# A change to a kernel

A Trainium2 kernel in Tile. Each change is traced through the code before it is run; then its result is given, and at the end why.

## The inputs

From the reference program:

~~~python
kernel_name = 'mk_adj_preln_d4_adj_128_e6a008'
~~~

The reference program's inputs, by name, type and shape:

~~~text
x: float32 [3327, 128]
adj: float32 [3327, 3327]
L0_gnn_W: float32 [128, 128]
L0_gnn_b: float32 [128]
L1_gnn_Wq: float32 [1024, 128]
L1_gnn_Wk: float32 [1024, 128]
L1_gnn_Wv: float32 [1024, 128]
L1_gnn_Wo: float32 [128, 1024]
L2_gnn_W_msg: float32 [128, 128]
L2_gnn_b_msg: float32 [128]
L2_gnn_W_ih: float32 [384, 128]
L2_gnn_W_hh: float32 [384, 128]
L2_gnn_b_ih: float32 [384]
L2_gnn_b_hh: float32 [384]
L3_gnn_W1: float32 [128, 128]
L3_gnn_b1: float32 [128]
L3_gnn_W2: float32 [128, 128]
L3_gnn_b2: float32 [128]
~~~

## The kernel

This version passes the check below. Parts that the changes do not touch are left out, as marked.

~~~python
from contextlib import ExitStack
import concourse.bass as bass
import concourse.tile as tile
from concourse import bass_isa, mybir
from concourse.masks import make_identity
from concourse._compat import with_exitstack
F32 = mybir.dt.float32
BF16 = mybir.dt.bfloat16
F16 = mybir.dt.float16
U16 = mybir.dt.uint16
I32 = mybir.dt.int32
U32 = mybir.dt.uint32
AF = mybir.ActivationFunctionType
ALU = mybir.AluOpType
AX = mybir.AxisListType
PSUM = bass.MemoryType.PSUM
DRAM = bass.MemoryType.DRAM
P = 128
N = 3327
D = 128
T = 26
NP = P * T
NH = 128
E = 8
EA = E + 1
HL = 2 * E
GP = NP * NH
QW = 476
EPS = 1e-5
ROW_PARTS = ((0, 112, T), (112, P - 1, T), (P - 1, P, T - 1))
SAFE = 60.0
Q_SCALE = 4096.0
K_SCALE = 512.0
S_SCALE = Q_SCALE * K_SCALE
def rows_of(t):
    return P if t < T - 1 else P - 1
def chunks(width, size):
    return [(a, min(size, width - a)) for a in range(0, width, size)]
def quads():
    return [(a, min(4, T - a)) for a in range(0, T, 4)]
def dram(ap, offset, dims):
    return bass.AP(tensor=ap.tensor, offset=ap.offset + offset, ap=dims)
@with_exitstack
# ... lines 44 to 66 left out
):
    nc = tc.nc
    const = ctx.enter_context(tc.tile_pool(name="const", bufs=1))
    dpool = ctx.enter_context(tc.tile_pool(name="dscratch", bufs=1, space=DRAM))
    ctx_at, ctx_st = ExitStack(), ExitStack()
    ident = const.tile([P, P], F32, name="ident")
    two_i = const.tile([P, P], BF16, name="two_i")
    ones = const.tile([P, 1], F32, name="ones")
    nc.vector.memset(ones, 1.0)
    eps_c = const.tile([P, 1], F32, name="eps_c")
    nc.vector.memset(eps_c, EPS)
    tiny_c = const.tile([P, 1], F32, name="tiny_c")
    nc.vector.memset(tiny_c, 1e-10)
    X_CUTS = (0, 2, 6, 12, 19, T)
    def load_x(dst, pieces=None):
        if pieces is None:
            nc.vector.memset(dst[96:P, T - 1, :], 0.0)
        for t0, t1 in list(zip(X_CUTS, X_CUTS[1:]))[pieces or slice(None)]:
            for p0, p1, n in ROW_PARTS if t1 == T else ((0, P, t1),):
                n = min(n, t1) - t0
                nc.sync.dma_start(dst[p0:p1, t0 : t0 + n], dram(x_in, (p0 * T + t0) * D, [[T * D, p1 - p0], [D, n], [1, D]]))
    weights = const
    def load_w(src, shape, name):
        w = weights.tile(shape, F32, name=name)
        nc.gpsimd.dma_start(w, src)
        return w
    deg = const.tile([P, T], F32, name="deg")
    last_row = const.tile([P, 1], F32, name="last_row")
    unsafe = const.tile([P, 1], F32, name="unsafe")
    n_gen = const.tile([P, 1], I32, name="n_gen")
    a_max = const.tile([P, T], F32, name="a_max")
    x_max = const.tile([P, 1], F32, name="x_max")
    q_max = const.tile([P, T], F32, name="q_max")
    k_max = const.tile([P, T], F32, name="k_max")
    low_bits = const.tile([P, T], F32, name="low_bits")
    for m in (a_max, q_max, k_max, low_bits):
        nc.vector.memset(m, 0.0)
    def over_t(small, t0=0, n=T):
        return small[:, t0 : t0 + n].unsqueeze(2).to_broadcast([P, n, D])
    def over_f(row, n):
        return row.unsqueeze(1).to_broadcast([P, n, D])
    def inv_sqrt(pool, src, name, scale=1.0, bias=0.0):
        r = pool.tile([P, T], F32, name=name)
        nc.scalar.activation(r, src, AF.Sqrt, bias=bias, scale=scale)
        nc.vector.reciprocal(r, r)
        return r
    CUTS = (0, T // 6, T // 2, T)
    def in_pieces(f, cuts=CUTS):
        todo = [slice(t0, t1) for t0, t1 in zip(cuts, cuts[1:]) if t1 > t0]
        def done(t):
            while todo and todo[0].stop <= t:
                p = todo.pop(0)
                f(p, p.stop - p.start)
        return done
    def layernorm_relu(pool, then=None, tmp=None):
        h = pool.tile([P, T, D], F32, name="h")
        xc = (tmp or pool).tile([P, T, D], F32, name="ln_xc")
        sq = (tmp or pool).tile([P, T, D], F32, name="ln_sq")
        mean = pool.tile([P, T], F32, name="ln_mean")
        var = pool.tile([P, T], F32, name="ln_var")
        rstd = pool.tile([P, T], F32, name="ln_rstd")
        def piece(p, n):
            nc.vector.tensor_reduce(mean[:, p], xs[:, p], AX.X, ALU.add)
            nc.vector.tensor_scalar_mul(mean[:, p], mean[:, p], 1.0 / D)
            nc.vector.tensor_sub(xc[:, p], xs[:, p], over_t(mean, p.start, n))
            nc.scalar.activation(sq[:, p], xc[:, p], AF.Square)
            nc.vector.tensor_reduce(var[:, p], sq[:, p], AX.X, ALU.add)
            nc.scalar.activation(rstd[:, p], var[:, p], AF.Sqrt, bias=eps_c, scale=1.0 / D)
            nc.vector.reciprocal(rstd[:, p], rstd[:, p])
            nc.vector.scalar_tensor_tensor(h[:, p], xc[:, p], 0.0, over_t(rstd, p.start, n), op0=ALU.max, op1=ALU.mult)
            if then is not None:
                then(h, p, n)
        return h, in_pieces(piece)
    def load_rows(dst, src, t, col0, w):
        def part(p0, p1):
            nc.sync.dma_start(dst[p0:p1, :w], dram(src, (p0 * T + t) * N + col0, [[T * N, p1 - p0], [1, w]]))
        if t < T - 1:
            part(0, P)
        else:
            part(0, 112)
            part(112, P - 1)
    def new_agg(pool):
        agg = pool.tile([P, NP], F32, name="agg")
        nc.vector.memset(agg[:, N:NP], 0.0)
        return agg
    def evacuate(agg, acc, scale=1.0):
        for c, (c0, w) in enumerate(chunks(N, 512)):
            if c % 2:
                nc.scalar.activation(agg[:, c0 : c0 + w], acc[c][:, :w], AF.Copy, scale=scale)
            else:
                nc.vector.tensor_scalar_mul(agg[:, c0 : c0 + w], acc[c][:, :w], scale)
    def adj_matmul(agg, lhs, on_tile=None, pool=None, bufs=3):
        cs = chunks(N, 512)
        with tc.tile_pool(name="adj_ps", bufs=1, space=PSUM) as ps, ExitStack() as own:
            ap = pool or own.enter_context(tc.tile_pool(name="adj_in", bufs=bufs))
            acc = [ps.tile([P, 512], F32, name=f"agg_ps{c}") for c in range(len(cs))]
            for t in range(T):
                kp = rows_of(t)
                a = ap.tile([P, N], F32, name="a")
# ... lines 166 to 171 left out
    def two_parts(pool):
        return [pool.tile([P, T, D], F16, name=f"part{i}") for i in range(2)]
    def split(parts, y, p, engine=None, scale=1.0):
        nc.scalar.activation(parts[0][:, p], y[:, p], AF.Copy, scale=scale)
        if scale == 1.0:
            (engine or nc.vector).tensor_sub(parts[1][:, p], y[:, p], parts[0][:, p])
        else:
            nc.vector.scalar_tensor_tensor(parts[1][:, p], y[:, p], scale, parts[0][:, p], op0=ALU.mult, op1=ALU.subtract)
    def adj_matmul_parts(agg, parts, pool, on_tile=None):
        cs = chunks(N, 512)
        with tc.tile_pool(name="adj_ps", bufs=1, space=PSUM) as ps:
            acc = [ps.tile([P, 512], F32, name=f"agg_ps{c}") for c in range(len(cs))]
            for t in range(T):
                a = pool.tile([P, N], BF16, name="a16")
# ... lines 186 to 198 left out
    def slots(nodes_t):
        return nodes_t.rearrange("f (p t) -> f t p", t=T)
    def transposed(pool, ps, src, name):
        dst = pool.tile([P, NP], F32, name=name)
        for i, (t0, n) in enumerate(quads()):
            tp = ps.tile([P, 4, P], F32, name="tp")
            for j in range(n):
                nc.tensor.transpose(tp[:, j, :], src[:, t0 + j, :], ident)
            if i % 2:
                nc.scalar.copy(slots(dst)[:, t0 : t0 + n, :], tp[:, :n, :])
            else:
                nc.vector.tensor_copy(slots(dst)[:, t0 : t0 + n, :], tp[:, :n, :])
        return dst
    x1d = dpool.tile([P, T, D], F32, name="x1d")
    kf = dpool.tile([EA, GP], F32, name="kf")
    qf = dpool.tile([EA, GP], F32, name="qf")
    kt = dpool.tile([HL, GP], F16, name="kt")
    qt = dpool.tile([HL, GP], F16, name="qt")
    vd = dpool.tile([GP, EA], F32, name="vd")
    ot = dpool.tile([EA, GP], F32, name="ot")
    adj16 = dpool.tile([T, P, N], BF16, name="adj16")
    keyd = dpool.tile([NH // 4, P, NP], F16, name="keyd")
    q_chunks = chunks(N, QW)
    adj_pools = [ctx_at.enter_context(tc.tile_pool(name="at_adj0", bufs=T))]
    a_first = []
    def doubled(pool, a, t, w):
        kp = rows_of(t)
        a2 = pool.tile([P, QW], BF16, name="a2")
        if w % 2:
            nc.gpsimd.memset(a2[:, w : w + 1], 0.0)
        if kp < P:
            nc.gpsimd.memset(a2[96:P], 0.0)
        nc.gpsimd.tensor_scalar(a2[:kp, :w], a, 2.0 * S_SCALE, None, op0=ALU.mult)
        return a2
    degd = dpool.tile([1, NP], F32, name="degd")
    deg_half = const.tile([P, QW], F32, name="deg_half")
    def add_to_sum(a2, c, first=False):
        w = q_chunks[c][1]
        if first:
            nc.gpsimd.tensor_copy(deg_half[:, :w], a2[:, :w])
        else:
            nc.gpsimd.tensor_tensor(deg_half[:, :w], deg_half[:, :w], a2[:, :w], op=ALU.add)
    def store_sum(c, dp, row):
        q0, w = q_chunks[c]
        nc.tensor.matmul(dp[:1, :w], ones, deg_half[:, :w], start=True, stop=True)
        nc.vector.tensor_scalar_mul(row[:1, :w], dp[:1, :w], 0.5 / S_SCALE)
        nc.sync.dma_start(degd[:, q0 : q0 + w], row[:1, :w])
    def node_quad(agg, ps, y, t0, n, scale=1.0):
        mp = ps.tile([P, 4, D], F32, name="mp")
        for j in range(n):
            nc.tensor.matmul(mp[:, j, :], slots(agg)[:, t0 + j, :], w0_s, start=True, stop=True)
        nc.vector.scalar_tensor_tensor(y, mp[:, :n, :], scale, over_f(b0_s, n), op0=ALU.mult, op1=ALU.add)
        nc.scalar.activation(y, y, AF.Silu)
# ... lines 252 to 258 left out
    PART = 4096.0
    X_PART = 512.0
    KEPT = list(range(6, T - 1, 2)) + [T - 3]
    TAIL = KEPT[:4]
    CS = chunks(N, 512)
    SLOT_CS = chunks(N, 512 // T * T)
    def words(a):
        return a.bitcast(BF16).rearrange("p (n two) -> p n two", two=2)
    ctx_0, ctx_kept, ctx_order = ExitStack(), ExitStack(), ExitStack()
    ctx_order.enter_context(tc.manual_schedule(engines=engines))
    pool = ctx_0.enter_context(tc.tile_pool(name="l0", bufs=1))
    ap = ctx_0.enter_context(tc.tile_pool(name="l0_in", bufs=3))
    ps0 = ctx_kept.enter_context(tc.tile_pool(name="l0_ps", bufs=1, space=PSUM))
    def load_a(t):
        a = ap.tile([P, N], F32, name="a")
        load_rows(a, adjT, t, 0, N)
        return a
    def part_products(acc, n, parts, t, a16, cs, last):
        widths = SLOT_CS if cs is SLOT_CS else CS
        kp = rows_of(t)
# ... lines 279 to 288 left out
    def new_acc():
        return [ps0.tile([P, 512], F32, name=f"agg_ps{c}") for c in range(len(CS))]
    def evacuate_chunk(agg, acc, c, engine_is_act):
        c0, w = CS[c]
        if engine_is_act:
            nc.scalar.copy(agg[:, c0 : c0 + w], acc[c][:, :w])
        else:
            nc.vector.tensor_copy(agg[:, c0 : c0 + w], acc[c][:, :w])
    with tc.tile_pool(name="l0_ln", bufs=1) as ln:
        xs = ln.tile([P, T, D], F32, name="xs")
# ... lines 299 to 302 left out
        first_root = ln.tile([P, 1], F32, name="first_root")
        nc.scalar.activation(first_root, eps_c, AF.Sqrt)
        eps_p = const.tile([P, 1], F32, name="eps_p")
        nc.vector.memset(eps_p, EPS / PART**2)
        h = pool.tile([P, T, D], F32, name="h")
        parts = two_parts(pool)
        xc = ln.tile([P, T, D], F32, name="ln_xc")
        sq = ln.tile([P, T, D], F32, name="ln_sq")
        mean, var, rstd = (ln.tile([P, T], F32, name=f"ln_{name}") for name in ("mean", "var", "rstd"))
        cuts = X_CUTS
        def centre(p, n):
            nc.vector.tensor_reduce(mean[:, p], xs[:, p], AX.X, ALU.add)
            nc.vector.tensor_scalar_mul(mean[:, p], mean[:, p], 1.0 / D)
            nc.vector.tensor_sub(xc[:, p], xs[:, p], over_t(mean, p.start, n))
            nc.scalar.activation(sq[:, p], xc[:, p], AF.Square)
        def spread(p, n):
            nc.vector.tensor_reduce(var[:, p], sq[:, p], AX.X, ALU.add)
            nc.scalar.activation(rstd[:, p], var[:, p], AF.Sqrt, bias=eps_p, scale=1.0 / (D * PART**2))
        def scaled(p, n):
            nc.vector.reciprocal(rstd[:, p], rstd[:, p])
            nc.vector.scalar_tensor_tensor(h[:, p], xc[:, p], 0.0, over_t(rstd, p.start, n), op0=ALU.max, op1=ALU.mult)
            nc.scalar.copy(parts[0][:, p], h[:, p])
            (nc.gpsimd if p.start > cuts[1] else nc.vector).tensor_sub(parts[1][:, p], h[:, p], parts[0][:, p])
# ... lines 326 to 331 left out
        def norm_piece(t):
            i = 2 + t // 2
            if i < len(pieces):
                for f in ((centre,), (spread, scaled))[t % 2]:
                    f(*pieces[i])
        right = ctx_st.enter_context(tc.tile_pool(name="l1_keep", bufs=1, side="right"))
        bits = pool.tile([P, N], I32, name="bits")
        acc = new_acc()
        kept = {}
        def first_product(t):
            a = load_a(t)
            part_products(acc, t, parts, t, words(a)[:, :, 1], SLOT_CS, t == T - 1)
            kp = rows_of(t)
            if t:
                nc.vector.tensor_tensor(bits[:kp], bits[:kp], a[:kp].bitcast(I32), op=ALU.bitwise_or)
            else:
                nc.vector.tensor_copy(bits, a.bitcast(I32))
            if t in KEPT:
                kept[t] = kept_pool.tile([P, N], BF16, name="a16")
                nc.scalar.copy(kept[t][:kp], a[:kp])
# ... lines 352 to 358 left out
        nc.gpsimd.affine_select(last_row, ones, pattern=[[0, 1]], compare_op=ALU.is_gt, fill=0.0, base=P - 1, channel_multiplier=-1)
        nc.gpsimd.tensor_scalar(last_row, last_row, -1.0, 1.0, op0=ALU.mult, op1=ALU.add)
    assert KEPT[0] >= 2 * (len(pieces) - 2)
    kept_pool = ctx_kept.enter_context(tc.tile_pool(name="l0_kept", bufs=len(KEPT)))
    for t in range(2 * (len(pieces) - 2), T):
        first_product(t)
    def bit_limits():
        halves = bits.bitcast(U16).rearrange("p (n two) -> p n two", two=2)
        nc.vector.tensor_reduce(low_bits[:, 0:1], halves[:, :, 0], AX.X, ALU.max)
        nc.vector.tensor_scalar(bits, bits, 0x7FFF0000, None, op0=ALU.bitwise_and)
        top = a_max[:, 0:1]
        nc.vector.tensor_reduce(top, halves[:, :, 1], AX.X, ALU.max)
        nc.vector.tensor_scalar(top, top, 0x3FFF, 0.0, op0=ALU.subtract, op1=ALU.max)
        nc.vector.tensor_scalar(top, top, 1000.0, 2.0, op0=ALU.mult, op1=ALU.add)
    agg = pool.tile([P, T, P], F32, name="agg")
# ... lines 374 to 376 left out
        c0, w = SLOT_CS[c]
# ... lines 378 to 382 left out
        for to, ps_in in zip(dst, src):
            nc.vector.tensor_copy(to, ps_in) if c % 2 else nc.scalar.copy(to, ps_in)
    x1 = pool.tile([P, T, D], F32, name="h")
    parts1 = [pool.tile([P, T, D], F16, name=f"part{i}") for i in range(2)]
    def rest_of(q):
        nc.vector.scalar_tensor_tensor(parts1[1][:, q], x1[:, q], X_PART, parts1[0][:, q], op0=ALU.mult, op1=ALU.subtract)
    behind = []
    for i, (t0, n) in enumerate(quads()):
        q = slice(t0, t0 + n)
        mp = ps0.tile([P, 512], F32, name=("mp", "agg_ps6", "agg_ps5")[i % 3])
# ... lines 393 to 402 left out
    x_r = right.tile([P, T, D], F32, name="x_r")
    zero = right.tile([HL, NH], F32, name="zero")
# ... lines 405 to 419 left out
    acc = new_acc()
# ... lines 421 to 443 left out
    y = pool.tile([P, T, D], F32, name="h")
    def mp_rows(c, mp):
        q = slice(4 * c, min(4 * c + 4, T))
        n = q.stop - q.start
        for j in range(n):
            r = q.start + j
            nc.tensor.matmul(mp[:, j, :], agg[:, r * P : (r + 1) * P], w0_s, start=True, stop=True)
        nc.vector.scalar_tensor_tensor(y[:, q], mp[:, :n, :], 1.0 / X_PART, over_f(b0_s, n), op0=ALU.mult, op1=ALU.add)
        nc.scalar.activation(y[:, q], y[:, q], AF.Silu)
        (nc.gpsimd if c else nc.vector).tensor_add(x_r[:, q], x_r[:, q], y[:, q])
    for c in range(len(CS)):
# ... lines 455 to 457 left out
        if c == 2:
            mp_rows(0, ps0.tile([P, 512], F32, name="mp").rearrange("p (n d) -> p n d", d=D))
    ctx_kept.close()
    def even(c):
        w = q_chunks[c][1]
        return w + w % 2
    def exp_of(a2, c):
        e = e_pool.tile([P, QW], F32, name="e")
        nc.scalar.activation(e[:, : even(c)], a2[:, : even(c)], AF.Exp, scale=1.0 / S_SCALE)
        return e
    JW = 12
    WJ = 4 * N // JW
    W4 = -(-WJ // 4)
    SIDES = ((kf, kt), (qf, qt))
    class Parting:
        def __init__(self, g):
            self.g, self.hi, self.lo, self.raw = g, [None] * 2, [None] * 2, [None] * 2
        def rows(self, ap, r):
            return dram(ap, r * GP + 4 * self.g * N, [[GP, E], [WJ, JW], [1, WJ]])
        def load(self, side):
            src = SIDES[side][0]
            self.raw[side] = kq0.tile([E * JW, WJ], F32, name="raw")
            nc.sync.dma_start(self.raw[side], self.rows(src, 0))
        def part(self, side, i):
            if i == 0:
                self.hi[side] = kq0.tile([E * JW, WJ], F16, name="hi")
                self.lo[side] = kq0.tile([E * JW, WJ], F16, name="lo")
            p = slice(i * W4, min((i + 1) * W4, WJ))
            raw, hi = self.raw[side][:, p], self.hi[side][:, p]
            nc.gpsimd.tensor_copy(hi, raw)
            nc.gpsimd.tensor_sub(self.lo[side][:, p], raw, hi)
        def store(self, side):
            dst = SIDES[side][1]
            nc.sync.dma_start(self.rows(dst, 0), self.hi[side])
            nc.sync.dma_start(self.rows(dst, E), self.lo[side])
        def at(self, t):
            for side, t0 in ((0, 6), (1, 16)):
                if t0 <= t < t0 + 4:
                    self.part(side, t - t0)
                if t == t0 + 4:
                    self.store(side)
            if t == 10:
                self.load(1)
    PARTING_TILES = (6, 7, 8, 9, 16, 17, 18, 19)
    def load_keys(g):
        k_in = kq.tile([P, NP], F16, name="k_in")
        nc.gpsimd.memset(k_in[:, N:], 0.0)
        for i in range(4):
            n0 = (4 * g + i) * N
            for j in range(2):
                r = 32 * i + HL * j
                nc.sync.dma_start(k_in[r : r + HL, :N], kt[:, n0 : n0 + N])
        return k_in
    def load_tile_keys(g):
        k = kq.tile([P, NP], F16, name="k_in")
        nc.sync.dma_start(k, keyd[g])
        return k.rearrange("r (t p) -> r t p", p=P)
    def store_tile_keys(n):
        g, t = divmod(2 * n, T)
        nc.sync.dma_start(keyd[g, :, t * P : (t + 2) * P], pairs[n].rearrange("r t p -> r (t p)"))
    def load_values(g):
        v4 = kq.tile([P, 4, T, EA], F32, name="v4")
        for i in range(4):
            n0 = (4 * g + i) * N
            nc.sync.dma_start(
                v4[:, i].rearrange("p t e -> p (t e)"),
                vd[n0 : n0 + NP, :].rearrange("(p t) e -> p (t e)", t=T),
            )
        return v4
    def load_rest(c, g):
        q0, w = q_chunks[c]
        q4 = kq.tile([P, QW], F16, name="q4")
        if w % 2:
            nc.gpsimd.memset(q4[:, w : w + 1], 0.0)
        for i in range(4):
            n0 = (4 * g + i) * N
            for j in range(2):
                r = 32 * i + HL * j
                nc.sync.dma_start(q4[r : r + HL, :w], dram(qt, E * j * GP + n0 + q0, [[0, 2], [GP, E], [1, w]]))
        return q4, load_values(g)
    KEYS_AHEAD = 7
    def key_pair(engine, k_ins, pairs):
        n, t = divmod(2 * len(pairs), T)
        k_in = k_ins[n]
        k = kq0.tile([P, 2, P], F16, name="k", bufs=KEYS_AHEAD + 1)
        src = slots(k_in)[:, t : t + 2, :]
        if engine is nc.vector:
            nc.vector.tensor_reduce(k, src.unsqueeze(3), AX.X, ALU.max)
        else:
            engine.tensor_copy(k, src)
        pairs.append(k)
    def load_projections(pool):
        w_st = pool.tile([D, 3, NH * E], F32, name="w_st")
        for i, w in enumerate((wq, wk, wv)):
            nc.gpsimd.dma_start(w_st[:, i, :], w)
        return w_st
    def store(dst, src, r, kp):
        for p0, p1 in ((0, kp),) if kp == P else ((0, 112), (112, kp)):
            nc.sync.dma_start(dst[r * P + p0 : r * P + p1], src[p0:p1])
    def project_rows(r, lhs, w_st, st, ps, scales=(Q_SCALE * D**-0.5, K_SCALE)):
        kp = rows_of(r)
        for i, (dst, mx) in enumerate(((qf, q_max), (kf, k_max))):
            pp = ps.tile([P, 2, 512], F32, name="pp", bufs=2)
            for c in range(2):
                nc.tensor.matmul(pp[:kp, c, :], lhs, w_st[:, i, c * 512 : c * 512 + 512], start=True, stop=True)
            s = st.tile([P, E * NH], F32, name="qk_st")
# ... lines 564 to 566 left out
        pp = ps.tile([P, 2, 512], F32, name="pp", bufs=2)
        for c in range(2):
            nc.tensor.matmul(pp[:kp, c, :], lhs, w_st[:, 2, c * 512 : c * 512 + 512], start=True, stop=True)
        s = st.tile([P, NH, EA], F32, name="v_st")
# ... lines 571 to 573 left out
    l1, st = (
        ctx_st.enter_context(tc.tile_pool(name=name, bufs=bufs, side="right", reuse_waits="tile"))
        for name, bufs in (("l1", 2), ("l1_st", 4))
    )
    ps = ctx_st.enter_context(tc.tile_pool(name="l1_ps", bufs=2, space=PSUM, reuse_waits="tile"))
    hT4, h4 = {}, {}
    w_st = l1.tile([D, 3, NH * E], F32, name="w_st", bufs=1)
    for i, w in enumerate((wq, wk, wv)):
        nc.sync.dma_start(w_st[:, i, :], w)
    def norm(c, stage):
        q = slice(4 * c, min(4 * c + 4, T))
        n = q.stop - q.start
        if stage == 0:
            mean, var = (l1.tile([P, 4], F32, name=f"ln_{name}") for name in ("mean", "var"))
            xc, sq = (l1.tile([P, 4, D], F32, name=f"ln_{name}") for name in ("xc", "sq"))
# ... lines 589 to 600 left out
        if stage == 2:
            _, h, _ = h4.pop(c)
            tp = ps.tile([P, 4, P], F32, name="tp")
            for j in range(n):
                nc.tensor.transpose(tp[:, j, :], h[:, j, :], ident)
            hT4[c] = l1.tile([P, 4, P], F32, name="hT")
            nc.vector.tensor_copy(hT4[c][:, :n], tp[:, :n])
    def store_x(c):
        q = slice(4 * c, min(4 * c + 4, T))
        nc.sync.dma_start(dram(x1d, q.start * P * D, [[D, P], [P * D, q.stop - q.start], [1, D]]), x_r[:, q])
    def more_rows(c):
        mp_rows(c, ps.tile([P, 4, D], F32, name="mp"))
# ... lines 613 to 616 left out
    def split_rows(dst, src, w, low):
        hi = side.tile([P, NP], F16, name="hi_rows")
        nc.vector.tensor_copy(hi[:, :w], src[:, :w])
        nc.vector.scalar_tensor_tensor(dst[:, :w], hi[:, :w], low, src[:, :w], op0=ALU.mult, op1=ALU.add)
    def load_raw(dst, src, g, w):
        for i in range(4):
            nc.sync.dma_start(dst[32 * i : 32 * i + 32, :w], dram(src, (4 * g + i) * N, [[GP, E], [0, 4], [1, w]]))
# ... lines 624 to 626 left out
    for g in range(2):
        raw = {}
        def keys(g=g, raw=raw):
            raw["k"] = side.tile([P, NP], F32, name="k_raw")
            nc.gpsimd.memset(raw["k"][:, N:], 0.0)
            load_raw(raw["k"], kf, g, N)
        def others(g=g, raw=raw):
            w = q_chunks[0][1]
            raw["q"] = side.tile([P, QW], F32, name="q_raw")
            load_raw(raw["q"], qf, g, w)
            raw["v"] = load_values(g)
        def parted(g=g, raw=raw):
            k_in = kq.tile([P, NP], F16, name="k_in")
            split_rows(k_in, raw["k"], NP, low_k)
            q4 = kq.tile([P, QW], F16, name="q4")
            split_rows(q4, raw["q"], q_chunks[0][1], low_q)
            first.append((q4, raw["v"]))
            k_ins.append(k_in)
# ... lines 645 to 654 left out
    for r in range(T):
# ... lines 656 to 664 left out
        if 3 + r == len(CS):
            ctx_0.close()
            kq = ctx_at.enter_context(tc.tile_pool(name="at_kq", bufs=2))
            e_pool = ctx_at.enter_context(tc.tile_pool(name="at_e", bufs=T // 2 + 1))
            kq0 = ctx_at.enter_context(tc.tile_pool(name="at_kq0", bufs=1))
            side = ctx_st.enter_context(tc.tile_pool(name="l1_side", bufs=1, side="right"))
            low_rows = []
            row = side.tile([P, 1], I32, name="row")
            nc.gpsimd.iota(row, pattern=[[0, 1]], base=0, channel_multiplier=1)
            for bit in (1, 2):
                odd = side.tile([P, 1], I32, name=f"odd{bit}")
                nc.vector.tensor_scalar(odd, row, bit, None, op0=ALU.bitwise_and)
                low = side.tile([P, 1], F32, name=f"low{bit}")
                nc.vector.tensor_scalar(low, odd, -1.0 / bit, None, op0=ALU.mult)
                low_rows.append(low)
            low_k, low_q = low_rows
        if 3 + r >= len(CS):
            while len(early) > n_early * (T - 1 - r) // (T + 3 - len(CS)):
                early.pop(0)()
        if r % 2 and r // 2 < len(CS):
            store_x(r // 2)
        if r == 1:
            store_sum(0, ps.tile([P, 512], F32, name="tp"), l1.tile([1, QW], F32, name="deg_row", bufs=1))
            nc.sync.dma_start(degd[:, N:], ones[:1])
    mx = side.tile([P, 5], F32, name="mx")
    for i, m in enumerate((q_max, k_max, a_max, low_bits, x_max)):
        nc.vector.tensor_reduce(mx[:, i : i + 1], m, AX.X, ALU.max)
    top = side.tile([P, 5], F32, name="mx_top")
    nc.gpsimd.partition_all_reduce(top, mx, P, bass_isa.ReduceOp.max)
    bound = side.tile([P, 1], F32, name="bound")
    nc.vector.tensor_mul(bound, top[:, 0:1], top[:, 1:2])
    nc.vector.tensor_scalar_mul(bound, bound, 1.01 * E / 2 / S_SCALE)
    nc.vector.tensor_add(bound, bound, top[:, 2:3])
    fits = side.tile([P, 6], F32, name="fits")
    for i, (value, limit, op) in enumerate(
        (
            (bound, SAFE / 2, ALU.is_le),
# ... lines 702 to 713 left out
    PAIRS = [2] * (T // 2)
    TRIPLES = [3] * ((T - 2) // 3) + [2]
    assert sum(PAIRS) == sum(TRIPLES) == T
    late_tiles = [sum(TRIPLES[: i + 1]) - 1 for i in range(len(TRIPLES))]
    PAIR_ORDER = "aAWlcW"
    ORDERS = {(3, 0): "aWAWbWBlc", (3, 1): "cWaWAbWlB", (2, 0): "WaWAlc", (2, 1): "WcWalA"}
    PIECES = {"a": (0, (0, 1)), "A": (0, (2, 3)), "b": (1, (0, 1)), "B": (1, (2, 3))}
    n_groups = NH // 4
    adj_pools.append(ctx_at.enter_context(tc.tile_pool(name="at_adj1", bufs=T)))
    with tc.tile_pool(name="at_in", bufs=1) as a_pool, tc.tile_pool(name="at_p", bufs=4) as p_pool, tc.tile_pool(
        name="at_ps", bufs=1, space=PSUM
    ) as ps:
        acc = ps.tile([P, 512], F32, name="acc")
        nc.vector.memset(acc, 0.0)
        def load_adj(c, t):
            q0, w = q_chunks[c]
            a = a_pool.tile([P, QW], F32, name="a_in", bufs=1)
            load_rows(a, adjT, t, q0, w)
            return a, t, w
        def store_adj(c, t, a2):
            q0, w = q_chunks[c]
            nc.sync.dma_start(adj16[t][:, q0 : q0 + w], a2[:, :w])
        class Banks:
            def __init__(self, pool):
                self.pool, self.turn, self.half = pool, 0, None
            def single(self):
                return self.pool.tile([P, 1, 512], F32, name="early", bufs=4), 0
            def pair(self):
                assert self.half is None
                self.turn ^= 1
                return self.pool.tile([P, 2, 512], F32, name=f"early{self.turn}"), 0
            def halves(self):
                if self.half is None:
                    self.half = self.pool.tile([P, 2, 512], F32, name=f"early{self.turn ^ 1}")
                    return self.half, 0
                half, self.half = self.half, None
                self.turn ^= 1
                return half, 1
        class Block:
            first_sum = None
            def __init__(self, c, g, t0, n, i, q4, v4, a_t, e, n_g, keys):
                self.c, self.g, self.t0, self.n, self.n_g, self.keys = c, g, t0, n, n_g, keys
                self.q4, self.v4, self.e = q4, v4, e
                self.a = [a_t[t0 + pos] for pos in range(n)]
                self.we = even(c)
                self.early = p_pool.tile([P, 9, QW], F32, name="p_early")
                self.late = p_pool.tile([P, 3, QW], F32, name="p_late")
                self.left = 4 * (n - 1) + 1
            def product(self, pos, i, sp, stop=True):
                r = slice(32 * i, 32 * i + 32)
                return nc.tensor.matmul(sp[:, : self.we], self.keys(self.t0 + pos)[r], self.q4[r, : self.we], start=True, stop=stop)
            def sums(self, pos, heads, together):
                we, place = self.we, 4 * pos + (heads[0] if pos < self.n - 1 else 0)
                n = len(heads) if together else 1
# ... lines 768 to 784 left out
            def late_ones(self):
                we, pos = self.we, self.n - 1
                late = ps.tile([P, 3, 512], F32, name="late")
                for i in range(3):
                    self.product(pos, i, late[:, i], stop=i >= 3 - self.n_g)
                for i in range(3 - self.n_g):
                    nc.tensor.matmul(late[:, i, :we], two_i, self.a[pos][:, :we], start=False, stop=True)
                nc.scalar.activation(self.late[:, :, :we], late[:, :, :we], AF.Exp, scale=1.0 / S_SCALE)
                g = self.late[:, 3 - self.n_g :, :we]
                nc.gpsimd.tensor_tensor(g, g, self.e[:, :we].unsqueeze(1).to_broadcast([P, self.n_g, we]), op=ALU.mult)
            def weigh(self, pos):
# ... lines 796 to 798 left out
                for i in range(4):
                    if pos < self.n - 1:
                        p = self.early[:, 4 * pos + i]
                    else:
                        p = self.late[:, i] if i < 3 else self.early[:, 4 * pos]
                    nc.tensor.matmul(
                        acc[32 * i : 32 * i + EA, :w],
                        self.v4[:kp, i, t, :],
                        p[:kp, :w],
# ... lines 808 to 810 left out
                if t == T - 1:
                    o4 = a_pool.tile([P, QW], F32, name="o4")
                    nc.vector.tensor_copy(o4[: 96 + EA, :w], acc[: 96 + EA, :w])
                    for i in range(4):
                        n0 = (4 * self.g + i) * N + q0
                        nc.sync.dma_start(ot[:, n0 : n0 + w], o4[32 * i : 32 * i + EA, :w])
        with tc.manual_schedule(engines=engines), ExitStack() as ctx_ps:
            ctx_ps0 = ExitStack()
            banks = Banks(ctx_ps0.enter_context(tc.tile_pool(name="at_ps0", bufs=1, space=PSUM)))
            groups = [(c, g) for c in range(len(q_chunks)) for g in range(n_groups)]
            n_pairs = n_groups * T // 2
            q4, v4 = first[0]
            a_t, a_next = a_first, []
            e_t, e_next = e_first, []
            to_store = [(0, t, a2) for t, a2 in enumerate(a_t)]
            to_sum, to_weigh = [], []
            n_weighed, n_tiles, n_block = 0, 0, 0
# ... lines 828 to 831 left out
            def weigh_next():
                nonlocal n_weighed
                block, pos = to_weigh.pop(0)
                block.weigh(pos)
                n_weighed += 1
            def events(c, g, t, n, a_in):
# ... lines 838 to 841 left out
                if c == 0:
                    if t == 0:
                        part = ahead_part
                    part.at(t)
                    if t == 20 and g + 1 < n_groups:
                        ahead_part = Parting((g + 3) % n_groups)
                        ahead_part.load(0)
# ... lines 849 to 851 left out
                if t == 10 and g == 1 and c:
                    store_sum(c, ps.tile([P, 3, 512], F32, name="late")[:, 0], a_pool.tile([P, QW], F32, name="o4"))
                if t % 2 and n_stored < len(pairs):
                    store_tile_keys(n_stored)
                    n_stored += 1
                if t % 2 and len(pairs) < n_pairs:
                    key_pair(nc.gpsimd if t == 5 else nc.vector, k_ins, pairs)
                if t == 14 and n + 1 < n_groups:
                    k_ins.append(load_keys(groups[n + 1][1]))
                if t == 4 and n_groups <= n < len(groups):
                    k_next = load_tile_keys(groups[n][1])
                if t == 6 and c + 1 < len(q_chunks):
                    for _ in range(min(len(to_store), 1 + T // n_groups)):
                        store_adj(*to_store.pop(0))
# ... lines 866 to 872 left out
            for n, (c, g) in enumerate(groups, 1):
                if n > 1:
                    q4, v4 = coming
                    k_now = k_next
                    if g == 0:
                        a_t, a_next = a_next, []
                        e_t, e_next = e_next, []
                        if c == 1:
                            ctx_ps0.close()
                            banks = Banks(ctx_ps.enter_context(tc.tile_pool(name="at_ps1", bufs=1, space=PSUM, reuse_waits="tile")))
                a_in, t0 = [], 0
                for i, size in enumerate(TRIPLES if c else PAIRS):
# ... lines 885 to 891 left out
                    ahead = 7 if c else 6
                    heads = 0
                    for step in order:
                        if step == "W":
                            if n_tiles + heads / 2 >= n_weighed + ahead:
                                weigh_next()
                        elif step == "l":
                            block.late_ones()
                        else:
                            pos, which = PIECES[step] if step != "c" else (size - 1, (3,))
                            heads += len(which)
                            block.sums(pos, which, c > 0)
                    n_tiles += size
                    n_block += 1
# ... lines 906 to 916 left out
    weights = ctx.enter_context(tc.tile_pool(name="weights", bufs=1))
    xs = weights.tile([P, T, D], F32, name="xs_late")
# ... lines 919 to 929 left out
    b_rz = weights.tile([D, 3], F32, name="b_rz")
    nc.vector.tensor_add(b_rz, b_ih_s, b_hh_s)
    wide = const.tile([P, 1], F32, name="wide")
    def scales(pool, d1):
        d1_in, d1_out = (pool.tile([P, T], F32, name=name) for name in ("d1_in", "d1_out"))
        into4, back4 = (pool.tile([P, 1], F32, name=name) for name in ("into4", "back4"))
        ends = pool.tile([P, 4], F32, name="ends")
        both = pool.tile([P, 2], F32, name="both")
# ... lines 938 to 940 left out
        sq = pool.tile([P, P + D], F32, name="w2_sq")
        nc.vector.memset(sq[:, :P], 1.0)
        nc.scalar.activation(sq[:, P:], w2_s, AF.Square)
        with tc.tile_pool(name="sc_ps", bufs=1, space=PSUM) as ps:
            c2 = ps.tile([P, D], F32, name="c2")
# ... lines 946 to 948 left out
        top = pool.tile([P, 2], F32, name="ends_top")
        nc.scalar.activation(top[:, 1:2], ends[:, 2:3], AF.Sqrt, bias=tiny_c)
        nc.vector.tensor_copy(top[:, 0:1], ends[:, 0:1])
        low = pool.tile([P, 2], F32, name="ends_low")
        nc.vector.tensor_scalar(low[:, 0:1], ends[:, 1:2], -(2.0**5), None, op0=ALU.mult)
        nc.vector.tensor_scalar(low[:, 1:2], ends[:, 3:4], -(2.0**12), None, op0=ALU.mult)
        fit = pool.tile([P, 2], F32, name="ends_fit")
# ... lines 956 to 959 left out
        inv = pool.tile([P, 2], F32, name="ends_inv")
# ... lines 961 to 968 left out
    yd = dpool.tile([NP, D], F32, name="yd")
    nd = dpool.tile([3, NP], BF16, name="nd")
    def tail(general):
        def adj_product(agg, y, parts, on_tile=None):
            if general:
                adj_matmul(agg, y, on_tile and (lambda t, kp, a: on_tile(t)), a_pool)
            else:
                adj_matmul_parts(agg, parts, a_pool, on_tile)
        def split_unless_general(parts, y, p, engine=None, scale=1.0):
            if not general:
                split(parts, y, p, engine, scale)
        with ExitStack() as s:
            pool = s.enter_context(tc.tile_pool(name="l23", bufs=1))
            parts = two_parts(pool)
            def halved(h, p, n):
                split_unless_general(parts, h, p, scale=PART)
            h, done = layernorm_relu(pool, halved)
            with tc.tile_pool(name="lo", bufs=3) as lo, tc.tile_pool(name="lo_ps", bufs=2, space=PSUM) as ps:
                wo_s = lo.tile([NH, E, D], F32, name="wo_s", bufs=1)
                nc.gpsimd.dma_start(wo_s, wo)
                for t in range(T):
                    kp = rows_of(t)
                    o = lo.tile([P, EA, NH], F32, name="o")
# ... lines 992 to 994 left out
                    inv = lo.tile([P, NH], F32, name="inv")
                    nc.vector.reciprocal(inv[:kp], o[:kp, E, :])
                    nc.vector.tensor_mul(o[:kp, :E, :], o[:kp, :E, :], inv[:kp].unsqueeze(1).to_broadcast([kp, E, NH]))
                    oT = lo.tile([NH, E, P], F32, name="oT")
                    for quad in range(2):
                        tp = ps.tile([P, 4, P], F32, name="tp")
                        for j in range(4):
                            nc.tensor.transpose(tp[:, j, :kp], o[:kp, 4 * quad + j, :], ident[:kp, :kp])
                        nc.scalar.copy(oT[:, 4 * quad : 4 * quad + 4, :kp], tp[:, :, :kp])
                    yp = ps.tile([P, D], F32, name="yp")
                    for e in range(E):
# ... lines 1006 to 1008 left out
            if not general:
                nc.sync.dma_start(deg, degd.rearrange("o (p t) -> (o p) t", t=T))
            d1 = inv_sqrt(pool, deg, "d1")
            d1_in, d1_out = d1, d1
            if not general:
                d1_in, d1_out, into4, back4 = scales(pool, d1)
            a_pool = s.enter_context(tc.tile_pool(name="adj_in", bufs=1 if general else 4))
            agg = new_agg(pool)
            hT = pool.tile([P, NP], F32, name="hT")
            left = quads()
            with tc.tile_pool(name="l2_tp", bufs=1, space=PSUM) as tps:
                def transpose_quad(t):
                    if t % 2 and left:
                        t0, n = left.pop(0)
                        tp = tps.tile([P, 4, P], F32, name="tp")
                        for j in range(n):
                            nc.tensor.transpose(tp[:, j, :], h[:, t0 + j, :], ident)
                        nc.vector.tensor_copy(slots(hT)[:, t0 : t0 + n, :], tp[:, :n, :])
# ... lines 1027 to 1029 left out
            yT = pool.tile([P, NP], F32, name="yT")
            with tc.tile_pool(name="l2_w", bufs=2) as wk2, tc.tile_pool(name="l2_ps", bufs=1, space=PSUM) as ps:
                for c0, w in chunks(NP, 512):
                    hc = hT[:, c0 : c0 + w]
                    mp = ps.tile([P, 512], F32, name="mp", bufs=2)
                    nc.tensor.matmul(mp[:, :w], w_msg_s, agg[:, c0 : c0 + w], start=True, stop=True)
                    msg = wk2.tile([P, 512], F32, name="msg")
                    nc.scalar.activation(msg[:, :w], mp[:, :w], AF.Relu, bias=b_msg_s, scale=1.0 if general else 0.5 / PART)
                    gates = []
                    for k in range(2):
                        gp = ps.tile([P, 512], F32, name=f"gp{k}")
                        nc.tensor.matmul(gp[:, :w], w_hh_s[:, k, :], hc, start=True, stop=False)
                        nc.tensor.matmul(gp[:, :w], w_ih_s[:, k, :], msg[:, :w], start=False, stop=True)
                        gate = wk2.tile([P, 512], F32, name=f"gate{k}")
# ... lines 1044 to 1046 left out
                    hn = ps.tile([P, 512], F32, name="hn")
                    nc.tensor.matmul(hn[:, :w], w_hh_s[:, 2, :], hc, start=True, stop=True)
                    inn = ps.tile([P, 512], F32, name="inn")
                    nc.tensor.matmul(inn[:, :w], w_ih_s[:, 2, :], msg[:, :w], start=True, stop=True)
                    n = wk2.tile([P, 512], F32, name="n")
# ... lines 1052 to 1058 left out
                y = pool.tile([P, T, D], F32, name="y")
                def weighted(h, p, n):
                    nc.vector.tensor_mul(y[:, p], h[:, p], over_t(d1_in, p.start, n))
                    split_unless_general(parts, y, p)
                h, done = layernorm_relu(pool, weighted)
                for t0, n in quads():
                    tp = ps.tile([P, 4, P], F32, name="tp", bufs=2)
# ... lines 1066 to 1070 left out
            hT = pool.tile([P, NP], F32, name="hT")
            left, right = quads(), quads()
            h_w2 = []
            with tc.tile_pool(name="l3_hw", bufs=1, space=PSUM) as tps:
                def project_quad(t):
# ... lines 1076 to 1079 left out
                    tp = tps.tile([P, 4, P], F32, name="tp")
# ... lines 1081 to 1085 left out
                    if not h_w2:
                        h_w2.append(pool.tile([P, T, D], F32, name="h"))
# ... lines 1088 to 1094 left out
            z = pool.tile([P, T, D], F32, name="ln_xc")
            zz = pool.tile([P, T, D], F32, name="ln_sq")
            nsq = pool.tile([P, T], F32, name="nsq")
            zT = pool.tile([P, NP], F32, name="hT")
            z2T = pool.tile([P, NP], F32, name="yT")
            n3 = pool.tile([P, 3, T], BF16, name="n3")
            n_rows = pool.tile([P, NP], BF16, name="n_rows")
            one_rows = pool.tile([P, P], BF16, name="one_rows")
            nc.vector.memset(one_rows, 1.0)
            with tc.tile_pool(name="l3_ps", bufs=2, space=PSUM) as ps:
                for t0, n in quads():
                    q = slice(t0, t0 + n)
                    zp = ps.tile([P, 4, D], F32, name="zp")
# ... lines 1108 to 1112 left out
                    tp = ps.tile([P, 4, P], F32, name="tp")
# ... lines 1114 to 1119 left out
            rest = pool.tile([P, 2, T], F32, name="n_rest")
# ... lines 1121 to 1129 left out
            top = pool.tile([P, T, 8], F32, name="top")
            idx = pool.tile([P, T, 8], U32, name="idx")
            near = pool.tile([P, T, 4], F32, name="near")
            sim = pool.tile([P, T, 4], F32, name="sim")
            deg2 = pool.tile([P, T], F32, name="deg2")
            d2 = pool.tile([P, T], F32, name="d2")
            d2_in = d2_out = d2
            if not general:
                d2_in = pool.tile([P, T], F32, name="d2_in")
                d2_out = pool.tile([P, T], F32, name="d2_out")
            y = pool.tile([P, T, D], F32, name="y")
            own = pool.tile([P, T], F32, name="own")
            own_i = pool.tile([P, T], I32, name="own_i")
            nc.gpsimd.iota(own_i, pattern=[[1, T]], base=0, channel_multiplier=T)
            nc.gpsimd.tensor_copy(own, own_i)
            first = pool.tile([P, T], F32, name="first")
# ... lines 1146 to 1163 left out
            with tc.tile_pool(name="l3_dps", bufs=2, space=PSUM) as ps:
                for t in range(T):
                    dist = pool.tile([P, N], F32, name=("ln_xc", "agg")[t % 2])
                    for h0, hw in chunks(N, 2048):
                        sp = ps.tile([P, 2048], F32, name="sp")
# ... lines 1169 to 1179 left out
            moved = pool.tile([P, T], F32, name="moved")
# ... lines 1181 to 1187 left out
            def gather(i):
# ... lines 1189 to 1191 left out
                rows = gpool.tile([P, n, 4 - near_0, D], F32, name=f"rows{turn}")
# ... lines 1193 to 1200 left out
                w = gpool.tile([P, n, 4, D], F32, name="w")
# ... lines 1202 to 1209 left out
            with tc.tile_pool(name="l3_g", bufs=1) as gpool:
                agg = new_agg(pool)
                adj_product(agg, y, parts, lambda t: gather(cuts.index(t)) if t in cuts[:n_beside] else None)
                with tc.tile_pool(name="l3_o", bufs=3) as opool, tc.tile_pool(name="l3_ops", bufs=3, space=PSUM) as ps:
                    to_write = quads()
                    for i in range(n_beside - 1, len(batches)):
                        if i >= n_beside:
                            gather(i)
                        while to_write and sum(to_write[0]) <= batches[i].stop:
                            t0, n = to_write.pop(0)
                            op = ps.tile([P, 4, D], F32, name="op")
                            for j in range(n):
                                nc.tensor.transpose(op[:, j, :], slots(agg)[:, t0 + j, :], ident)
                            o = opool.tile([P, 4, D], F32, name="o")
# ... lines 1224 to 1228 left out
            if not general:
                need = pool.tile([P, 1], F32, name="need")
# ... lines 1231 to 1237 left out
    with tc.For_i(0, n_once, 1):
        with tc.tile_pool(name="g0", bufs=1) as pool:
# ... lines 1240 to 1242 left out
            colsum = pool.tile([P, NP], F32, name="colsum")
            nc.vector.memset(colsum, 0.0)
            def add_rows(t, kp, a):
                nc.vector.tensor_add(colsum[:kp, :N], colsum[:kp, :N], a[:kp])
            for src in (h, None):
                agg = new_agg(pool)
                adj_matmul(agg, src or y, add_rows if src else None)
                y = pool.tile([P, T, D], F32, name="y")
                with tc.tile_pool(name="g0_ps", bufs=3, space=PSUM) as ps:
# ... lines 1252 to 1255 left out
            with tc.tile_pool(name="g0_dps", bufs=1, space=PSUM) as ps:
                dp = ps.tile([P, T], F32, name="dp")
# ... lines 1258 to 1261 left out
        with tc.tile_pool(name="g1", bufs=1) as pool, tc.tile_pool(name="g1_st", bufs=2) as st, tc.tile_pool(
# ... lines 1263 to 1270 left out
        with tc.tile_pool(name="ga", bufs=1) as pool:
            fill = pool.tile([P, NP], F32, name="fill")
# ... lines 1273 to 1275 left out
        with tc.tile_pool(name="sh", bufs=2) as pool, tc.tile_pool(name="sh_ps", bufs=2, space=PSUM) as ps:
            with tc.For_i(0, NH, 1) as hd:
                kh = pool.tile([E, N], F32, name="kh")
                qh = pool.tile([E, NP], F32, name="qh")
                nc.sync.dma_start(kh, kf[:E, bass.ds(hd * N, N)])
                nc.sync.dma_start(qh[:, :N], qf[:E, bass.ds(hd * N, N)])
                shift = pool.tile([P, T], F32, name="shift")
                for t in range(T):
                    kp = rows_of(t)
                    a = pool.tile([P, N], F32, name="a")
                    load_rows(a, adj, t, 0, N)
                    m2 = pool.tile([P, 2], F32, name="m2")
                    for half, (h0, hw) in enumerate(chunks(N, 2048)):
                        sp = ps.tile([P, 2048], F32, name="sp")
# ... lines 1290 to 1298 left out
        with tc.tile_pool(name="gb", bufs=2) as pool, tc.tile_pool(name="gb_ps", bufs=2, space=PSUM) as ps, tc.tile_pool(
            name="gb_acc", bufs=1, space=PSUM
        ) as ps_acc:
            acc = ps_acc.tile([P, 512], F32, name="gacc")
            nc.vector.memset(acc, 0.0)
            with tc.For_i(0, NH // 4, 1) as g:
                k4 = pool.tile([P, NP], F32, name="gk4")
                v4 = pool.tile([P, 4, T, EA], F32, name="gv4")
# ... lines 1307 to 1312 left out
                for q0, w in chunks(N, QW):
                    q4 = pool.tile([P, QW], F32, name="gq4")
                    for i in range(4):
                        nc.sync.dma_start(q4[32 * i : 32 * i + EA, :w], qf[:, bass.ds(g * (4 * N) + i * N + q0, w)])
                    for t in range(T):
                        kp = rows_of(t)
                        a = pool.tile([P, QW], F32, name="ga_in")
                        load_rows(a, adjT, t, q0, w)
                        p4 = pool.tile([P, 4, QW], F32, name="gp4")
                        for i in range(4):
                            r = slice(32 * i, 32 * i + EA)
                            sp = ps.tile([P, 512], F32, name="gsp")
# ... lines 1325 to 1330 left out
                    o4 = pool.tile([P, QW], F32, name="go4")
# ... lines 1332 to 1336 left out
def kernel(**inputs):
# ... lines 1338 to 1364 left out
    for name, v in arrays.items():
        v = np.ascontiguousarray(v)
        sent[f"in_{name}_dram"] = v
        args.append(nc.dram_tensor(f"in_{name}_dram", v.shape, mybir.dt.from_np(v.dtype), kind="ExternalInput").ap())
    args.append(nc.dram_tensor("out_0_dram", (N, D), F32, kind="ExternalOutput").ap())
# ... lines 1370 to 1374 left out
~~~

## The check

Each version is built for the chip and then run in the instruction-level simulator with its race detector on. The run must end, and the outputs must be finite and agree with the reference within bounds. A version can fail by a data race, a semaphore race, a deadlock, NaN or inf, wrong values, a read of memory that it has not written, or a refusal by the build. The simulator fills memory that was never written with NaN and refuses most reads of bytes that still belong to an earlier tile. Tile gives a tile its slot at its first write; tiles of one tag take their slots in the order in which the code first writes them, while other ready work may be reordered; a deadlock over slots is found when the kernel is built.

## Change 1, to the kernel above

~~~diff
--- before.py
+++ after.py
@@ -238,11 +238,19 @@
             nc.gpsimd.tensor_copy(deg_half[:, :w], a2[:, :w])
         else:
             nc.gpsimd.tensor_tensor(deg_half[:, :w], deg_half[:, :w], a2[:, :w], op=ALU.add)
-    def store_sum(c, dp, row):
+    SUM_ROWS = 96
+    def sum_columns(c, acc):
+        w = q_chunks[c][1]
+        parts = chunks(w, SUM_ROWS)
+        for j, (m0, n) in enumerate(parts):
+            nc.tensor.matmul(acc[:n, QW + j : QW + j + 1], deg_half[:, m0 : m0 + n], ones, start=True, stop=True)
+        return QW + len(parts)
+    def store_sums(c, o):
         q0, w = q_chunks[c]
-        nc.tensor.matmul(dp[:1, :w], ones, deg_half[:, :w], start=True, stop=True)
-        nc.vector.tensor_scalar_mul(row[:1, :w], dp[:1, :w], 0.5 / S_SCALE)
-        nc.sync.dma_start(degd[:, q0 : q0 + w], row[:1, :w])
+        whole = w // SUM_ROWS
+        nc.sync.dma_start(dram(degd, q0, [[1, SUM_ROWS], [SUM_ROWS, whole]]), o[:SUM_ROWS, QW : QW + whole])
+        if w % SUM_ROWS:
+            nc.sync.dma_start(dram(degd, q0 + whole * SUM_ROWS, [[1, w % SUM_ROWS], [1, 1]]), o[: w % SUM_ROWS, QW + whole : QW + whole + 1])
     def node_quad(agg, ps, y, t0, n, scale=1.0):
         mp = ps.tile([P, 4, D], F32, name="mp")
         for j in range(n):
@@ -684,8 +692,13 @@
         if r % 2 and r // 2 < len(CS):
             store_x(r // 2)
         if r == 1:
-            store_sum(0, ps.tile([P, 512], F32, name="tp"), l1.tile([1, QW], F32, name="deg_row", bufs=1))
-            nc.sync.dma_start(degd[:, N:], ones[:1])
+            dp = ps.tile([P, 512], F32, name="tp")
+            end = sum_columns(0, dp)
+            sums = l1.tile([P, 512], F32, name="deg_sums", bufs=1)
+            for n, c0, c1 in ((SUM_ROWS, QW, end - 1), (QW % SUM_ROWS, end - 1, end)):
+                nc.vector.tensor_copy(sums[:n, c0:c1], dp[:n, c0:c1])
+            store_sums(0, sums)
+            nc.sync.dma_start(degd[:, N:], zero[:1, :1])
     mx = side.tile([P, 5], F32, name="mx")
     for i, m in enumerate((q_max, k_max, a_max, low_bits, x_max)):
         nc.vector.tensor_reduce(mx[:, i : i + 1], m, AX.X, ALU.max)
@@ -809,8 +822,12 @@
                         stop=(t == T - 1),
                     )
                 if t == T - 1:
-                    o4 = a_pool.tile([P, QW], F32, name="o4")
-                    nc.vector.tensor_copy(o4[: 96 + EA, :w], acc[: 96 + EA, :w])
+                    o4 = a_pool.tile([P, 512], F32, name="o4")
+                    sums = self.c and self.g == 0
+                    end = sum_columns(self.c, acc) if sums else w
+                    nc.vector.tensor_copy(o4[: 96 + EA, :end], acc[: 96 + EA, :end])
+                    if sums:
+                        store_sums(self.c, o4)
                     for i in range(4):
                         n0 = (4 * self.g + i) * N + q0
                         nc.sync.dma_start(ot[:, n0 : n0 + w], o4[32 * i : 32 * i + EA, :w])
@@ -849,8 +866,6 @@
                 if t == 17:
                     while to_sum:
                         add_to_sum(*to_sum.pop(0))
-                if t == 10 and g == 1 and c:
-                    store_sum(c, ps.tile([P, 3, 512], F32, name="late")[:, 0], a_pool.tile([P, QW], F32, name="o4"))
                 if t % 2 and n_stored < len(pairs):
                     store_tile_keys(n_stored)
                     n_stored += 1
@@ -889,7 +904,7 @@
                         keys = lambda t, g=g: pairs[(g * T + t) // 2][:, t % 2]
                     block = Block(c, g, t0, size, i, q4, v4, a_t, e_t[i], n_g, keys)
                     to_weigh += [(block, pos) for pos in range(size)]
-                    ahead = 7 if c else 6
+                    ahead = 7 if c else 8
                     heads = 0
                     for step in order:
                         if step == "W":
@@ -1008,6 +1023,8 @@
                     done(t + 1)
             if not general:
                 nc.sync.dma_start(deg, degd.rearrange("o (p t) -> (o p) t", t=T))
+                nc.vector.tensor_scalar_mul(deg, deg, 0.5 / S_SCALE)
+                nc.vector.tensor_add(deg[:, T - 1 : T], deg[:, T - 1 : T], last_row)
             d1 = inv_sqrt(pool, deg, "d1")
             d1_in, d1_out = d1, d1
             if not general:
~~~

### Trace

1. The hunks, in order.
- Hunk 1: `store_sum` becomes `sum_columns` (matmuls into PSUM columns `QW + j`, with `deg_half` stationary and `ones` moving) and `store_sums` (DMAs from SBUF to `degd`).
- Hunk 2: at `r == 1`, PSUM tag `tp`, new SBUF tag `deg_sums` `[P, 512]` in `l1`; the pad of `degd` comes from `zero`.
- Hunk 3: tag `o4` widens to 512; `weigh` puts the sums into `acc` when `self.c and self.g == 0`.
- Hunk 4: the `store_sum` call at `t == 10 and g == 1` goes, with its `late` and `o4` tiles.
- Hunk 5: `ahead` for `c == 0` goes from 6 to 8; touches tags `p_early`, `p_late` (`bufs=4`) and `v4` (`bufs=2`).
- Hunk 6: `deg` is scaled, and `last_row` is added to column `T - 1`.

2. Shapes. `q_chunks` has six chunks of 476 and one of 3327 − 2856 = 471. `chunks(476, 96)` gives 96, 96, 96, 96, 92; `chunks(471, 96)` ends in 87. `end` is 481 in both cases, inside the 512 columns of one bank. Each matmul has `lhsT` `[128, n]`, `rhs` `[128, 1]` and output `[n, 1]` at partition 0, all fp32. Contraction and output sizes agree.

3. Is the first DMA of `store_sums` legal? The destination is `[[1, SUM_ROWS], [SUM_ROWS, whole]]`, with `whole` = 4. Partition p, column j lands at `q0 + p + 96 j`, which is the node whose sum sits in `acc[p, QW + j]`, so the addresses are right. The last dimension steps 96 elements, however. The Trainium skill, "DMA: Bandwidth & Descriptors", says a strided last dimension lowers to one descriptor per element and advises rearranging. That is 384 descriptors, far below 65,535 per engine. Every printed `dram(...)` pattern of the passing kernel ends in a unit step, and this is the first that does not. Whether the builder refuses such a pattern the Trainium skill does not say, so this remains a risk of refusal and not a finding. The second DMA, 92 partitions by `[1, 1]`, writes `q0 + 384` to `q0 + 475`, or 87 elements up to 3326 for the last chunk.

4. Hunk 2. The copies cover `[:96, 476:480]` and `[:92, 480:481]`, exactly what the five matmuls wrote in `dp` and what `store_sums` reads from `sums`. `degd[:, N:]` is one element, index 3327. The writer of `zero` is left out (lines 405 to 419, right after its allocation). `deg_sums` adds 2048 − 1920 = 128 bytes a partition (1904 was already padded to 1920), as does `o4`.

5. Do the `start=True` matmuls spoil the attention sums in `acc`? The Trainium skill, "PSUM — Partial Sum Buffer", says a first matmul clears the written-bits, not the data, over the whole bank on the quadrants written, and that matmuls complete in program order. `sum_columns` runs under `t == T - 1`, after the four `stop` matmuls of that group. It clears bits on partitions 0 to 95 and leaves columns `:w` intact for the copy. The `start` argument of `weigh` is left out. If it is set at t = 0, the next group resets its quadrants anyway. If it were never set, successive groups would add onto each other, since no printed line zeroes `acc` again. Either way cleared bits lead to an overwrite at t = 0, which is the wanted effect.

6. Does `tensor_copy(o4[: 96 + EA, :end], acc[: 96 + EA, :end])` read unwritten PSUM? Partitions 96 to 104 of columns 476 to 480, rows 92 to 95 of column 480, and columns 471 to 475 in the last chunk get no value from this group. `nc.vector.memset(acc, 0.0)` wrote the whole tile at allocation, and `acc` is one tile for the whole phase. The read is covered.

7. Is `deg_half` complete and still chunk c when `weigh` reaches it? The old read stood at `g == 1`, `t == 10`. The new read is `weigh` of tile 25 of group (c, 0). With `ahead = 7` it is traced roughly seven tiles into group (c, 1), before t = 10 or near it. The drain `if t == 17: while to_sum` precedes it: entries for chunk c are drained at the latest at t = 17 of (c, 0), and the next drain, which may carry `first=True` for chunk c + 1, is at t = 17 of (c, 1). The filling of `to_sum` is left out. The printed lines place both the old and the new read between the same two drains. Tile orders the GpSimd writes against the TensorE read.

8. Hunk 4 removes one allocation each of `late` and `o4`. The waits that go are on the previous `late` release and the previous `o4` release. The next allocation under each tag takes those waits in turn, so nothing is left unordered.

9. Does `ahead = 8` exhaust the four `at_p` slots? For c = 0 blocks are pairs; block b has `n_tiles` = 2b and needs block b − 4 released, meaning tiles up to 2b − 7 weighed, so `n_weighed` ≥ 2b − 6 before its first write. The choice of `order` is left out; take `PAIR_ORDER = "aAWlcW"`. The first W has heads = 4 and fires when 2b + 2 ≥ `n_weighed` + 8. The second has heads = 5 and fires when 2b + 2.5 ≥ `n_weighed` + 8.
- b = 0, 1, 2: 4.5 < 8, no weighing.
- b = 3: first W, 8 ≥ 8, `n_weighed` = 1; second, 8.5 ≥ 9 fails.
- b = 4: steps `a` and `A` come first and write `p_early` of block 4, with `n_weighed` = 1. The need is 2.

10. Follow that. Blocks 0 to 3 hold all four `p_early` slots. Block 0's tile is still read by `weigh(1)`: for i = 3 with `pos == n - 1` it takes `self.early[:, 4 * pos]`. That call is traced at block 4's first W, after `a` and `A`. The first write to block 4's `p_early`, in `sums` for `a` (partly left out), waits for block 0's release, which waits for the TensorE matmuls of `weigh(1)`.

11. Is that a cycle? Under `tc.manual_schedule` TensorE's order is products of `a`, products of `A`, then `weigh(1)`. Those products need PSUM slots of `early`. With `together` false, the path appears to be `single()` with `bufs=4`: `a` and `A` take four tiles, one per head. Their slots were last used by block 3 (heads of `A`, `c` and earlier), which are released by block 3's evacuations, and those do not wait on block 4. So all four products issue, TensorE reaches `weigh(1)` (10 ≥ 9), block 0 is released and the stalled writes proceed. `weigh(1)` needs only block 0's data. The bank choice is left out; at pool size `at_ps0` has four free banks beside `acc` and `late`, which matches four singles.

12. Steady state: block b starts with `n_weighed` = 2b − 7; the first W fires, the second (2b + 2.5 ≥ 2b + 2) fires too. `p_late` is written at `l`, after the first W, with block b − 4 released. The margin is exactly zero banks, repeated each block. The previous group's `v4` is released about three blocks into the next group; the trace point of `load_rest` is left out, and a load traced before that would wait only on the Sync queue.

13. Hunk 6. Index 3327 is partition 127, t = 25. `last_row` is 1 − (127 − p > 0), so 1 only there. The pad becomes 0 + 1 = 1, as before, and the scale `0.5 / S_SCALE` is unchanged.

14. Weighing. No fault is certain from the printed lines. Two risks stand. The strided last dimension in `store_sums` meets the builder first, at `r == 1`, and would be a refusal, but no rule states it. The slot wait under `ahead = 8` would be a deadlock at build, and `bufs=4` on `early` closes it with no margin. The riskiest new access is the widened read of `acc`, closed by `nc.vector.memset(acc, 0.0)`. The forecast is a pass, with refusal the likeliest alternative.

Verdict before the run: it passes the check (chance of passing: 50 in 100).

### Result

The version passed the check. It also gave the right result on a Trainium2 chip.

## Why change 1 passed

A near version read memory that it had not written, or went out of bounds:

~~~text
RuntimeError: Attempt to read data for psum tensor tp_1373 (id: 33) accessed memory that's potentially conflicting with
  - agg_ps3_761 (line 298, id: 18)
~~~

From that version to this one:

~~~diff
--- before.py
+++ after.py
@@ -696,5 +696,6 @@
             end = sum_columns(0, dp)
             sums = l1.tile([P, 512], F32, name="deg_sums", bufs=1)
-            nc.vector.tensor_copy(sums[:SUM_ROWS, QW:end], dp[:SUM_ROWS, QW:end])
+            for n, c0, c1 in ((SUM_ROWS, QW, end - 1), (QW % SUM_ROWS, end - 1, end)):
+                nc.vector.tensor_copy(sums[:n, c0:c1], dp[:n, c0:c1])
             store_sums(0, sums)
             nc.sync.dma_start(degd[:, N:], zero[:1, :1])
~~~

The weak place was the PSUM copy at `r == 1`. `chunks(476, 96)` gives 96, 96, 96, 96, 92, so the fifth matmul of `sum_columns` writes only partitions 0 to 91 of column 480.

The near version copied `dp[:SUM_ROWS, QW:end]`, which includes partitions 92 to 95 of column 480. `dp` is a fresh `tp` tile in `l1_ps`, opened after `ctx_kept.close()`, and nothing clears it. Those bytes still belonged to an earlier tile, and the message shows a read of `tp_1373` conflicting with `agg_ps3_761`. The message does not name the instruction, but this copy is the only line that differs.

The deciding rule is the checker's, stated under "The check" and applied in the message: most reads of bytes that still belong to an earlier tile are refused, and this copy's read was one. The loop over `(SUM_ROWS, QW, end - 1)` and `(QW % SUM_ROWS, end - 1, end)` reads `[:96, 476:480]` and `[:92, 480:481]`, exactly what was written.

The wide copy of `acc[: 96 + EA, :end]` in `weigh` also overreads the matmul outputs. It is covered by `nc.vector.memset(acc, 0.0)` on that same tile.

`store_sums` never reads the four stale elements, so the near version would likely be harmless on a chip (not run).

The trace in hindsight. Step 4 decided it: the copies match what the five matmuls wrote. Step 6 closed the wide read of `acc`. Step 14 ranked that read riskiest, while the near version broke at the `dp` copy.

Step 9 has one false number: "b = 0, 1, 2: 4.5 < 8". At b = 2 the second W gives 6.5, still below 8. Step 6 leaves out rows 87 to 91 of column 480 in the last chunk, where the fifth matmul writes only 87 rows; the same memset covers them.

Steps 4 (the writer of `zero`), 5, 7 and 9 to 12 rested on left-out lines; `PAIR_ORDER` and `single()` were assumed.

The result settles both open doubts. The strided last dimension in `store_sums` builds and gave right values on the chip, and `ahead = 8` builds without a slot deadlock.

To carry over. When matmuls fill a PSUM tile in pieces and the last piece is shorter, compare the evacuating copy's partitions and columns with each piece's output. A wider read is accepted only where something, such as a memset, wrote those bytes under the same tile.
